# A change to a kernel

A Trainium2 kernel in raw Bass. Each change is traced through the code before it is run; then its result is given, and at the end why.

## The inputs

From the reference program:

~~~python
kernel_name = 'mk_xattn_ffn_d1_seqx_r8_e41e6f'
_drawn_inputs = setup_inputs
def setup_inputs(seed: int=0):
    np.random.seed(seed)
    _w = jnp.asarray
    def _rec_inputs():
        import jax
        import jax.numpy as jnp
        _rk = jax.random.key(seed)
        x = 7.22e-05 + 1 * jax.random.normal(jax.random.fold_in(_rk, 1), (32, 64, 256), jnp.float32)
        _lenS = 64 - jax.random.randint(jax.random.fold_in(_rk, 7), (32,), 0, max(1, 64 // 4) + 1, jnp.int32)
        _lenS2 = 64 - jax.random.randint(jax.random.fold_in(_rk, 8), (32,), 0, max(1, 64 // 4) + 1, jnp.int32)
        _ctx_2048P = jax.random.normal(jax.random.fold_in(_rk, 11), (32, 16, 256), jnp.float32)
        _ctx_2048c = jax.random.dirichlet(jax.random.fold_in(_rk, 511), 0.3 * jnp.ones((16,), jnp.float32), (32, 64))
        _ctx_2048t = jnp.einsum('bsk,bkd->bsd', _ctx_2048c, _ctx_2048P)
        _ctx_2048t = _ctx_2048t * jax.lax.rsqrt(jnp.mean(jnp.square(_ctx_2048t)) + 1e-12) * 0.953939
        ctx_2048 = 4.13588e-05 + 0.999923 * (_ctx_2048t + 0.3 * jax.random.normal(jax.random.fold_in(_rk, 611), (32, 64, 256), jnp.float32))
        return (x, ctx_2048)
    x, ctx_2048 = _rec_inputs()
    def _L0_xattn_setup():
        import jax, jax.numpy as jnp
        import numpy as np
        N_HEAD = 8
        key = jax.random.key(seed)
        k1, k2, k3 = jax.random.split(key, 3)
        b, d, m = (4, 128, 256)
        c, n = (128, 256)
        q = jax.random.normal(k1, (b, d, m), dtype=jnp.float32)
        k = jax.random.normal(k2, (d // d * b, d, n), dtype=jnp.float32).reshape(b, d, n)
        v = jax.random.normal(k3, (b, c, n), dtype=jnp.float32)
        return {'q': q, 'k': k, 'v': v}
    _L0_xattn_all = _L0_xattn_setup()
    _L0_xattn_in = {k: v for k, v in _L0_xattn_all.items() if k in ()}
    del _L0_xattn_all
    def _L0_ffn_setup():
        import jax, jax.numpy as jnp
        import numpy as np
        NUM_EXPERTS = 8
        TOP_K = 2
        EMB = 256
        MLP = 512
        B, S = (4, 128)
        key = jax.random.key(seed)
        ks = jax.random.split(key, 5)
        scale_x = 1.0
        return {'x': jax.random.normal(ks[0], (B, S, EMB), dtype=jnp.float32), 'gate_kernel': jax.random.normal(ks[1], (EMB, NUM_EXPERTS), dtype=jnp.float32) / np.sqrt(EMB), 'w0_kernel': jax.random.normal(ks[2], (NUM_EXPERTS, EMB, MLP), dtype=jnp.float32) / np.sqrt(EMB), 'w1_kernel': jax.random.normal(ks[3], (NUM_EXPERTS, EMB, MLP), dtype=jnp.float32) / np.sqrt(EMB), 'wo_kernel': jax.random.normal(ks[4], (NUM_EXPERTS, MLP, EMB), dtype=jnp.float32) / np.sqrt(MLP)}
    _L0_ffn_all = _L0_ffn_setup()
    _L0_ffn_in = {k: v for k, v in _L0_ffn_all.items() if k in ('gate_kernel', 'w0_kernel', 'w1_kernel', 'wo_kernel')}
    del _L0_ffn_all
    return {'x': x, 'ctx_2048': ctx_2048, 'L0_ffn_gate_kernel': _L0_ffn_in['gate_kernel'], 'L0_ffn_w0_kernel': _L0_ffn_in['w0_kernel'], 'L0_ffn_w1_kernel': _L0_ffn_in['w1_kernel'], 'L0_ffn_wo_kernel': _L0_ffn_in['wo_kernel']}
def setup_inputs(seed=0):
    import zlib
    import numpy as np
    out = dict(_drawn_inputs(seed))
    spreads = {}
    factors = {}
    for name, (base, spread) in spreads.items():
        noise = np.random.default_rng([zlib.crc32(name.encode()), seed]).standard_normal(out[name].shape)
        drawn = base * np.exp(spread * noise) if base else spread * noise
        out[name] = jnp.asarray(drawn.astype(out[name].dtype))
    for name, factor in factors.items():
        out[name] = (out[name] * factor).astype(out[name].dtype)
    return out
~~~

## The kernel

This version passes the check below. Parts that the changes do not touch are left out, as marked.

~~~python
import concourse.bass as bass
from concourse import mybir
from contextlib import ExitStack
def xattn_ffn_kernel(nc, x, ctx_in, gate_w, w0, w1, wo, out):
    f32 = mybir.dt.float32
    f16 = mybir.dt.float16
    bf16 = mybir.dt.bfloat16
    i32 = mybir.dt.int32
    u32 = mybir.dt.uint32
    ALU = mybir.AluOpType
    ACT = mybir.ActivationFunctionType
    AX = mybir.AxisListType
    P = 128
    B, S, M = x.shape
    HD = 8
    T = B * S // P
    ST = T // 2
    G = P // HD
    PAIRS = G // 2
    EPS = 1e-5
    SCALE = float(HD) ** -0.5
    QPARTS, KPARTS = 2, 3
    HR = QPARTS * KPARTS * HD
    MXP = 2
    ROWS = HR + MXP
    IMG = 64 + HR
    MXSCALE = 2.0 ** 14
    LEAD = 16
    TURN = 2
    STEPS = T * PAIRS
    PTN = 8
    EXPS = 3
    BW = 64
    SLOT_OF_Q = (1, 3, 2, 0)
    WINDOW = ((9, 36), (45, 63), (18, 45), (0, 9))
    E, _, F = w0.shape
    TOPK = 2
    KC, FC = M // P, F // P
    NT = B * S * TOPK // P + E - 1
    PAY = 3
    WSCALE = 2.0 ** 12
# ... lines 42 to 63 stand in the diff
            slots["logits", logits_at[t, p]] = len(slots)
    for n in range(ST - 2, UNITS):
        slots["rows", n] = len(slots)
        slots["logits", n] = len(slots)
    ctx = ExitStack()
    with ctx:
        def sb(name, shape, dt=f32):
            return ctx.enter_context(nc.sbuf_tensor(name, shape, dt))
        def sem(name):
            return ctx.enter_context(nc.semaphore(name))
        def tile_of(a, t):
            rows = a.rearrange("b r m -> (b r) m")[P * t:P * t + P]
            return rows.rearrange("(p hd) m -> hd p m", p=PAIRS)
        x_rows = x.rearrange("(s u c) r m -> s (c r) u m", u=2, c=2)
        q_img = nc.dram_tensor("q_img", [3, IMG, PAIRS * 2 * M], f16).ap()
        k_img = nc.dram_tensor("k_img", [3, IMG, PAIRS * 2 * M], bf16).ap()
        acc = nc.dram_tensor("acc", [ST, P, 2, 2 * M], f32).ap()
        rden = nc.dram_tensor("rden", [ST, G, 2 * M], f32).ap()
        xacc = out.rearrange("b r m -> (b r) m")
        ROW0 = 1
        xrow = nc.dram_tensor("xrow", [ROW0 + B * S, M], f32).ap()
        xacc_rows = xacc.rearrange("(s u p) m -> s p u m", u=2, p=P)
        xrow_rows = xrow[ROW0:ROW0 + B * S].rearrange("(s u p) m -> s p u m", u=2, p=P)
        q_sb = sb("q_sb", [P, T, M])
# ... lines 88 to 90 left out
        c_sb = wo_sb[:, 0:T, :]
# ... lines 92 to 105 left out
        normed = sb("normed", [P, 2, M])
        qpart = sb("qpart", [P, QPARTS, 2, M], f16)
        kpart = sb("kpart", [P, KPARTS, 2, M], bf16)
        Q = [sb(f"Q{i}", [P, PAIRS, 2, M], f16) for i in range(3)]
        K = [sb(f"K{i}", [P, PAIRS, 2, M], bf16) for i in range(3)]
        kc = sb("kc", [P, 2 * M], bf16)
        mx = sb("mx", [P, 2, 2, 2, PAIRS])
        mp = sb("mp", [P, 2, 2, 2, MXP, PAIRS], f16)
        mrow = sb("mrow", [2 * MXP * PAIRS, 2, M], f16)
# ... lines 115 to 140 left out
        gT = q_sb[:, 0:2].rearrange("p u (k m) -> p (u k) m", m=P)
        x2 = q_sb[:, 2:4]
# ... lines 143 to 151 left out
        last = Q[2].rearrange("p j u m -> p (j u m)").bitcast(f32).rearrange("p (a u m) -> p a u m", a=4, u=2)
        x_last, x2_last, inv_last, normed_last = (last[:, i] for i in range(4))
# ... lines 154 to 177 left out
        rest = q_sb.rearrange("p t m -> p (t m)").bitcast(f16)
# ... lines 179 to 191 left out
        x_in = [sem(f"x_in{i}") for i in range(ST)]
        c_in = [sem(f"c_in{i}") for i in range(ST)]
# ... lines 194 to 203 left out
        nbias_done = sem("nbias_done")
# ... lines 205 to 212 left out
        qk_in = [sem(f"qk_in{i}") for i in range(3)]
        max_full = sem("max_full")
        max_read = sem("max_read")
        mp_chain = sem("mp_chain")
        mp_done = sem("mp_done")
        ring_full = sem("ring_full")
        ring_read = sem("ring_read")
        mrow_in = [sem(f"mrow_in{i}") for i in range(2)]
        pv_full = sem("pv_full")
        pv_read = sem("pv_read")
        acc_out = sem("acc_out")
        den_in = sem("den_in")
        rd_done = sem("rd_done")
        rd_out = sem("rd_out")
        num_in = sem("num_in")
        prod_done = sem("prod_done")
        x2_done = sem("x2_done")
        x2_out = sem("x2_out")
        unperm_fill = sem("unperm_fill")
        unperm_full = sem("unperm_full")
        xl_in = sem("xl_in")
        x2l_done = sem("x2l_done")
        x2l_out = sem("x2l_out")
        x2g_out = sem("x2g_out")
        veps3_done = sem("veps3_done")
        rstd3_done = sem("rstd3_done")
        ln3_done = sem("ln3_done")
        onehot_done = sem("onehot_done")
        pay_done = sem("pay_done")
        pool_told = sem("pool_told")
        w_in = sem("w_in")
        gate_in = sem("gate_in")
        pool_waited = sem("pool_waited")
        zero_out = sem("zero_out")
        ln2 = sem("ln2")
        ln2_done = sem("ln2_done")
        row_out = sem("row_out")
        veps2_done = sem("veps2_done")
        rstd2_done = sem("rstd2_done")
        top_chain = sem("top_chain")
        top_done = sem("top_done")
        gap_done = sem("gap_done")
        tables = sem("tables")
        norm_in = sem("norm_in")
        norm_done = sem("norm_done")
        e2_done = sem("e2_done")
        count_done = sem("count_done")
# ... lines 260 to 282 left out
        def bank(key):
            return ring_ps[slots[key] % EXPS]
# ... lines 285 to 311 left out
        def _(sp):
            def store_stack(g, k_too=True):
                if g >= 3:
                    sp.wait_ge(qk_in[g % 3], g // 3 * 64)
                for img, part, split in ((k_img, kpart, k_split), (q_img, qpart, q_split))[not k_too:]:
                    sp.wait_ge(split, g + 1)
                    for h in range(2):
                        half = slice(64 * h, 64 * h + 64)
                        for a in range(QPARTS):
                            r = 64 * h + HR // 2 * a
                            dst = img[g % 3, r:r + HR // 2].rearrange("(b d) (p n) -> (d p) b n", d=HD, p=PAIRS)
                            if img is k_img:
                                src = part[half].rearrange("r b u m -> r b (u m)")
                            else:
                                src = part[half, a:a + 1].rearrange("r o u m -> r o (u m)").broadcast_to([64, KPARTS, 2 * M])
                            sp.dma_start(dst, src).then_inc(stack_out, 16)
            def load_qk(g):
                if g >= 3:
                    sp.wait_ge(ring_full, slots["exp", PAIRS * (2 * (g - 3) + 2) - 1, 1] + 1)
                else:
                    sp.wait_ge(img_fill, 96)
                sp.wait_ge(stack_out, (g + 1) * 128)
                for i in range(2):
                    pairs = slice(PAIRS // 2 * i, PAIRS // 2 * (i + 1))
# ... lines 336 to 347 stand in the diff
            def store_last_rows(n):
                i = n - (ST - 2)
                sp.wait_ge(ln3_done, i + 1)
                if i == 1:
                    sp.dma_start(xrow_rows[ST - 2], normed[:, :, :]).then_inc(row_out, 16)
                    sp.dma_start(xacc_rows[ST - 2], x2).then_inc(x2g_out, 16)
                else:
                    u = i // 2
                    sp.dma_start(xrow_rows[ST - 1][:, u, :], normed_last[:, u, :]).then_inc(row_out, 16)
                    sp.dma_start(xacc_rows[ST - 1][:, u, :], x2_last[:, u, :]).then_inc(x2l_out, 16)
            def store_acc(s):
                sp.wait_ge(pv_read, 2 * s + 2)
                sp.dma_start(acc[s].rearrange("r f n -> r (f n)"),
                             pvs.rearrange("p f u m -> p (f u m)")).then_inc(acc_out, 16)
            def load_den(s):
                sp.wait_ge(acc_out, (s + 1) * 16)
                if s > 0:
                    sp.wait_ge(rd_done, s)
                blocks = acc[s].rearrange("(j r) f n -> f r j n", j=4)
                for q in range(4):
                    r = (HD + 1) * q + HD if q < 3 else HD
                    sp.dma_start(den[32 * q:32 * q + 32, :], blocks[q // 3][r]).then_inc(den_in, 16)
            def load_num(s):
                if s > 0:
                    sp.wait_ge(x2_done, s)
                blocks = acc[s].rearrange("(j r) f n -> f j r n", j=4)
                for q in range(4):
                    r = (HD + 1) * q if q < 3 else 0
                    sp.dma_start(num[32 * q:32 * q + 32].rearrange("p u m -> p (u m)"),
                                 blocks[q // 3][:, r:r + HD]).then_inc(num_in, 16)
                sp.dma_start(xn[:, :, :], x_rows[s]).then_inc(num_in, 16)
            def store_rd(s):
                sp.wait_ge(rd_done, s + 1)
                sp.dma_start(rden[s].rearrange("g (c n) -> (g c) n", c=HD), rd[:, :]).then_inc(rd_out, 16)
            def load_rb(s):
                sp.wait_ge(rd_out, (s + 1) * 16)
                if s > 0:
                    sp.wait_ge(x2_done, s)
                sp.dma_start(rb.rearrange("p u m -> p (u m)"),
                             rden[s][:, None, :].broadcast_to([G, HD, 2 * M])).then_inc(num_in, 16)
            for t in range(6):
# ... lines 389 to 427 stand in the diff
                store_last_rows(n)
            sp.wait_ge(x2_out, (ST - 2) * 16)
            sp.wait_ge(x2g_out, 16)
            sp.wait_ge(x2l_out, 32)
            sp.wait_ge(y_out, NT * 16)
        @block.gpsimd
        def _(g):
            g.memset(mhalf[:, :], -0.5).then_inc(pool_fill, 1)
            g.memset(ident[:, :], 0.0).then_inc(pool_fill, 1)
            g.memset(identh[:, :], 0.0).then_inc(pool_fill, 1)
            g.wait_ge(pool_fill, 3)
            for m in (ident, identh):
                g.affine_select(out=m[:, :], in_=m[:, :], compare_op=ALU.not_equal, fill=1.0,
                                base=0, pattern=[[-1, P]], channel_multiplier=1).then_inc(consts, 1)
            def split_k(s):
                k = c_sb[:, 2 * s:2 * s + 2, :]
                g.wait_ge(c_in[s], 32)
                if s > 0:
                    g.wait_ge(stack_out, s * 128)
                g.tensor_copy(kpart[:, 0], k).then_inc(k_chain, 1)
# ... lines 448 to 453 left out
            def split_q(s):
                q = q_sb[:, 2 * s:2 * s + 2, :]
# ... lines 456 to 469 left out
            def residual_norm(s):
# ... lines 471 to 473 left out
                if s > 0:
                    g.wait_ge(row_out, s * 16)
                    g.wait_ge(ring_full, slots["rows", s - 1] + 1)
                for u in range(2):
                    last = g.tensor_scalar(normed[:, u, :], x2[:, u, :], mv2[:, u, 0:1], rstd2[:, u:u + 1],
# ... lines 479 to 522 left out
            def load_wo(e):
                if e < E // 2:
                    g.wait_ge(k_split, ST)
                    for m in range(ST):
                        g.wait_ge(ring_read, slots["v", m] + 1)
# ... lines 528 to 563 left out
                load_w1(e)
            for e in range(4):
                load_wo(e)
            g.wait_ge(norm_in, 1)
            g.tensor_tensor(norm[:, :], norm[:, :], mone[:, :], ALU.pow).then_inc(norm_done, 1)
            g.wait_ge(onehot_done, 1)
            for c in range(PAY):
                if c == 1:
                    g.wait_ge(pay_done, 1)
                g.tensor_tensor(told[:, c, 1], onehot_t[:, 1], pay[:, c, 1, :, None].broadcast_to([P, T, NT]),
                                ALU.mult).then_inc(pool_told, 1)
            def gather(sl):
                g.wait_ge(gidx_done, sl.t + 1)
                if sl.has(-2):
                    g.wait_ge(x_turned, sl.t - 1)
                g.sem_inc(pool_waited, 1)
                g.indirect_dma_start(gx[sl.par], None, xrow, bass.IndirectOffsetOnAxis(ap=gidx[sl.par][:, 0:1], axis=0)
                                     ).then_inc(gx_in[sl.par], 16)
            def scatter(sl):
                g.wait_ge(y_done, sl.t + 1)
                g.wait_ge(y_out, sl.t * 16)
                g.sem_inc(pool_waited, 1)
                g.indirect_dma_start(xacc, bass.IndirectOffsetOnAxis(ap=sidx[sl.par][:, 0:1], axis=0), y_sb[sl.par],
                                     None, compute_op=ALU.add).then_inc(y_out, 16)
            g.wait_ge(row_out, UNITS * 16)
            g.wait_ge(zero_out, 16)
            gather(Slots(0, 0))
            gather(Slots(0, 1))
            g.wait_ge(x2_out, (ST - 2) * 16)
            g.wait_ge(x2g_out, 16)
            g.wait_ge(x2l_out, 32)
            def experts(sl):
                if sl.has(2):
                    gather(sl.at(2))
                if sl.has(-1):
                    scatter(sl.at(-1))
            run_slots(g, experts)
        @block.scalar
        def _(a):
            def evac_v(g):
                ps = flat(bank(("v", g))).rearrange("p (b x) -> p b x", x=32)
                blocks = vT[:, 16 * g:16 * g + 16]
                first = blocks[:, :, 0:18].rearrange("p b (v w) -> p b v w", v=2)[:, :, :, 0:HD]
                second = blocks[:, :, 28:64].rearrange("p b (v w) -> p b v w", v=2)[:, :, :, HD:2 * HD]
                a.wait_ge(ring_full, slots["v", g] + 1)
                a.activation(first, ps[:, :, 0:16].rearrange("p b (v d) -> p b v d", d=HD), ACT.Copy)
                a.activation(second, ps[:, :, 16:32].rearrange("p b (v d) -> p b v d", d=HD),
                             ACT.Copy).then_inc(ring_read, 1)
            def evac_max(t):
                n = slots["max", t]
                a.wait_ge(ring_full, n + 1)
                if t >= 2:
# ... lines 616 to 621 stand in the diff
                a.activation(gT.rearrange("p k t -> p (k t)")[:, 0:w], flat(bank(("rows", m)))[:, 0:w],
                             ACT.Copy).then_inc(ring_read, 1)
            def evac_logits(m):
                a.wait_ge(ring_full, slots["logits", m] + 1)
                if m > 0:
                    a.wait_ge(top_done, m)
                n = len(unit_tiles[m])
                a.activation(lgs[:, 0:n, :], bank(("logits", m))[:, 0:n, 0:E], ACT.Copy).then_inc(ring_read, 1)
            def exp(i, h):
                key = ("exp", i, h)
                if h == 0 and i % 2 == 0 and i >= 4:
                    a.wait_ge(pv_full, 2 * (i // 2 - 2) + 2)
                a.wait_ge(ring_full, slots[key] + 1)
                a.activation(pt[:, (2 * i + h) % PTN, :, :], bank(key)[:, :, :], ACT.Exp, scale=SCALE).then_inc(ring_read, 1)
            def evac_pv(t):
                a.wait_ge(pv_full, 8 * (t + 1))
                if t % 2 == 0 and t >= 2:
                    a.wait_ge(acc_out, t // 2 * 16)
                a.activation(pvs[:, :, t % 2, :], pv_ps[:, :, :], ACT.Copy).then_inc(pv_read, 1)
            def normalise(t):
                a.activation(q_sb[:, t, :], q_sb[:, t, :], ACT.Identity, bias=nbias[:, t:t + 1],
                             scale=rstd[:, t:t + 1]).then_inc(qna_done, 1)
            for t in range(6):
                a.dma_start(c_sb[:, t, :], tile_of(ctx_in, t)).then_inc(c_in[t // 2], 16)
            a.wait_ge(kc_fill, 1)
            for k in range(3):
                for img, fill in ((k_img, kc), (q_img, kc.bitcast(f16))):
                    a.dma_start(img[k, HR:64].rearrange("r (p n) -> (r p) n", p=PAIRS), fill[:, :]).then_inc(img_fill, 16)
            for k in range(3):
                a.dma_start(K[k][IMG:IMG + MXP].rearrange("r p u m -> r (p u m)"), kc[0:16, :]).then_inc(kc_in, 16)
            a.wait_ge(k_split, 1)
            for h in range(2):
                for i in range(QPARTS):
                    r = 64 * h + HR // 2 * i
                    a.dma_start(k_img[0, r:r + HR // 2].rearrange("(b d) (p n) -> (d p) b n", d=HD, p=PAIRS),
                                kpart[64 * h:64 * h + 64].rearrange("r b u m -> r b (u m)")).then_inc(stack_out, 16)
# ... lines 658 to 675 stand in the diff
                exp(i, 0)
                exp(i, 1)
                if p == 1 and t > 0:
# ... lines 679 to 684 stand in the diff
                    evac_logits(logits_at[t, p])
            evac_pv(T - 1)
            for m in range(ST - 2, UNITS):
                evac_rows(m)
                evac_logits(m)
            a.wait_ge(gap_done, UNITS)
            a.activation(e2[:, :], gap[:, :], ACT.Exp).then_inc(e2_done, 1)
            def evac_x(sl):
                a.wait_ge(x_turned, sl.t + 1)
                if sl.has(-2):
                    a.wait_ge(h1_full, sl.t - 1)
                a.activation(xT[sl.par], ring_ps[1][:, 0, :], ACT.Copy).then_inc(xT_done, 1)
            def evac_inter(sl):
                a.wait_ge(inter_turned, sl.t + 1)
                if sl.has(-2):
                    a.wait_ge(y_full, sl.t - 1)
                a.activation(interT[sl.par], flat(ring_ps[0]), ACT.Copy).then_inc(interT_done, 1)
            evac_x(Slots(0, 0))
            def experts(sl):
                if sl.has(-1):
                    evac_inter(sl.at(-1))
# ... lines 706 to 714 left out
        def _(v):
            ln_count = [0]
            def ln1_stats(a, b):
                for t in range(a, b):
                    if t % 2 == 0:
                        v.wait_ge(x_in[t // 2], 32)
                    v.bn_stats(stats[:, t, :], q_sb[:, t, :]).then_inc(ln, 1)
# ... lines 722 to 728 left out
            def ln1_bias(a, b, n):
                v.wait_ge(rstd_done, n)
                v.scalar_tensor_tensor(nbias[:, a:b], mv[:, a:b, 0], -1.0, rstd[:, a:b],
                                       op0=ALU.mult, op1=ALU.mult).then_inc(nbias_done, 1)
# ... lines 733 to 740 left out
            for t in range(2):
                v.tensor_scalar(q_sb[:, t, :], q_sb[:, t, :], mv[:, t, 0:1], rstd[:, t:t + 1],
                                ALU.subtract, ALU.mult).then_inc(qn_done, 1)
            v.wait_ge(qn_done, 2)
            v.tensor_copy(qpart[:, 0], q_sb[:, 0:2, :]).then_inc(q_chain, 1)
            v.wait_ge(q_chain, 1)
            v.tensor_tensor(qpart[:, 1], q_sb[:, 0:2, :], qpart[:, 0], ALU.subtract).then_inc(q_split, 1)
# ... lines 748 to 752 left out
            def reduce(n):
                t, p = n // PAIRS, n % PAIRS
# ... lines 755 to 757 left out
            def parts(t):
                b = t % 2
                v.wait_ge(max_read, PAIRS * (t + 1))
                if t >= 2:
                    v.wait_ge(ring_full, slots["max", t - 2] + 1)
# ... lines 763 to 778 left out
            def choose(m):
                tiles = unit_tiles[m]
                n = len(tiles)
                v.wait_ge(ring_read, slots["logits", m] + 1)
                for u in range(n):
                    v.max(top[:, u, :], lgs[:, u, :]).then_inc(top_chain, 1)
                v.wait_ge(top_chain, top_before[m] + n)
                v.tensor_tensor(gap[:, tiles[0]:tiles[0] + n], top[:, 0:n, 1], top[:, 0:n, 0], ALU.subtract).then_inc(gap_done, 1)
                for u in range(n):
                    v.max_index(topi[:, u, :], top[:, u, :], lgs[:, u, :]).then_inc(top_chain, 1)
                v.wait_ge(top_chain, top_before[m] + 2 * n)
                v.tensor_copy(chosen[:, :, tiles[0]:tiles[0] + n],
                              topi[:, 0:n, 0:TOPK].rearrange("p u k -> p k u")).then_inc(top_done, 1)
            def recip(s):
                v.wait_ge(den_in, (s + 1) * 64)
                if s > 0:
                    v.wait_ge(rd_out, s * 16)
                v.reciprocal(rd[:, :], den[:, :]).then_inc(rd_done, 1)
            for i in range(-LEAD, STEPS - LEAD):
                t, p = i // PAIRS, i % PAIRS
                n = i + LEAD
# ... lines 800 to 815 stand in the diff
                op.then_inc(chain, 1)
                v.wait_ge(chain, links[0])
            def count(m, tiles):
                v.wait_ge(top_done, m + 1)
                a, n = tiles[0], len(tiles)
                then(v.tensor_tensor(A[:, :, a:a + n], chosen[:, :, a:a + n, None].broadcast_to([P, TOPK, n, E]),
                                     iota_e[:, None, None, :].broadcast_to([P, TOPK, n, E]), ALU.is_equal))
                then(v.tensor_tensor(cnt[:, a:a + n], A[:, 0, a:a + n], A[:, 1, a:a + n], ALU.add))
                for t in tiles:
                    at = tile_order.index(t)
                    if at + 1 < T:
                        then(v.tensor_tensor(before_t[:, tile_order[at + 1]], before_t[:, t], cnt[:, t], ALU.add))
                    else:
                        v.tensor_tensor(rowcount[:, :], before_t[:, t], cnt[:, t], ALU.add).then_inc(count_done, 1)
            def residual_last(u):
                v.wait_ge(unperm_full, 2 * u + 1)
                then(v.reciprocal(inv_last[:, u, :], max_ps[u][:, 1, 0, :]))
                v.wait_ge(unperm_full, 2 * u + 2)
                then(v.tensor_tensor(inv_last[:, u, :], max_ps[u][:, 0, 0, :], inv_last[:, u, :], ALU.mult))
                v.wait_ge(xl_in, 16)
                v.tensor_tensor(x2_last[:, u, :], inv_last[:, u, :], x_last[:, u, :], ALU.add).then_inc(x2l_done, 1)
                v.wait_ge(x2l_done, u + 1)
            def stats_last(x, a):
                n = len(x)
                for i in range(n):
                    then(v.bn_stats(stats3[:, a + i, :], x[i]))
                for i in range(n):
                    then(v.bn_aggr(mv3[:, a + i, :], stats3[:, a + i, :]))
                v.tensor_scalar(veps3[:, a:a + n], mv3[:, a:a + n, 1], EPS, None, ALU.add).then_inc(veps3_done, 1)
            def norm_last(out, x, a, n):
                v.wait_ge(rstd3_done, n)
                for i in range(len(x)):
                    last_op = v.tensor_scalar(out[i], x[i], mv3[:, a + i, 0:1], rstd3[:, a + i:a + i + 1],
                                              ALU.subtract, ALU.mult)
                last_op.then_inc(ln3_done, 1)
            rows_stats(ST - 3)
            v.wait_ge(tables, 7)
            v.wait_ge(k_split, ST)
            then(v.memset(before_t[:, 0], 0.0))
            for k in range(TOPK):
                then(v.tensor_copy(pay[:, 0, k, :], token1[:, :]))
# ... lines 857 to 867 stand in the diff
            v.tensor_tensor(x2, num[:, :, :], xn[:, :, :], ALU.add).then_inc(x2_done, 1)
            v.wait_ge(x2_done, ST - 1)
            x2_pair = [x2[:, u, :] for u in range(2)]
            stats_last(x2_pair, 0)
            norm_last([normed_last[:, 0, :]], [x2_last[:, 0, :]], 2, 1)
            v.wait_ge(row_out, (ST - 2) * 16)
            v.wait_ge(ring_full, slots["rows", ST - 3] + 1)
            norm_last([normed[:, u, :] for u in range(2)], x2_pair, 0, 2)
            residual_last(1)
            stats_last([x2_last[:, 1, :]], 3)
            choose(ST - 2)
            norm_last([normed_last[:, 1, :]], [x2_last[:, 1, :]], 3, 3)
            count(ST - 2, unit_tiles[ST - 2])
            choose(ST - 1)
            count(ST - 1, unit_tiles[ST - 1])
            choose(ST)
            count(ST, unit_tiles[ST])
            v.wait_ge(e2_done, 1)
            v.tensor_scalar(norm[:, :], e2[:, :], 1.0, None, ALU.add).then_inc(norm_in, 1)
            then(v.scalar_tensor_tensor(spare[:, :, :], cnt[:, :, :], 0.0,
# ... lines 888 to 987 left out
        def _(pe):
            def scores_max(n):
                t, p = n // PAIRS, n % PAIRS
                g, u = t // 2, t % 2
                if p == 0 and u == 0:
                    pe.wait_ge(qk_in[g % 3], (g // 3 + 1) * 64)
                if n >= 2:
                    pe.wait_ge(max_read, n - 1)
                for mt in range(2):
                    for h in range(2):
                        r = 64 * h
                        last = nc.tensor.matmul(max_ps[n % 2][:, h, mt, :],
                                                lhsT=Q[g % 3][r:r + HR, p, u, mt * P:(mt + 1) * P],
                                                rhs=K[g % 3][r:r + HR, p, u, :], start=True, stop=True)
                last.then_inc(max_full, 1)
            def free_ring(key):
                n = slots[key]
                if n >= EXPS:
                    pe.wait_ge(ring_read, n - EXPS + 1)
            def make_v(g):
                free_ring(("v", g))
                if g == 0:
                    pe.wait_ge(consts, 6)
                pe.wait_ge(c_in[g], 32)
                ps = flat(bank(("v", g)))
                for u in range(2):
                    for nt in range(2):
                        i = 2 * u + nt
                        last = nc.tensor.matmul(ps[:, i * P:(i + 1) * P], lhsT=c_sb[:, 2 * g + u, nt * P:(nt + 1) * P],
                                                rhs=perm[:, :], start=True, stop=True)
                last.then_inc(ring_full, 1)
            def turn_max(t):
                free_ring(("max", t))
                pe.wait_ge(mp_done, t + 1)
                for mt in range(2):
                    last = nc.tensor.transpose(bank(("max", t))[0:2 * MXP * PAIRS, 0, 64 * mt:64 * mt + 64].bitcast(f16),
                                               mp[:, t % 2, mt].rearrange("p h r j -> p (h r j)"), identh[:, :])
                last.then_inc(ring_full, 1)
            def turn_rows(m):
                free_ring(("rows", m))
                n = len(unit_tiles[m])
                if m < ST - 2:
                    rows_of = normed
                    pe.wait_ge(ln2_done, m + 1)
                else:
                    rows_of = (normed_last[:, 0:1], normed, normed_last[:, 1:2])[m - (ST - 2)]
# ... lines 1034 to 1039 left out
            def unpermute(u):
                if u == 0:
                    pe.wait_ge(unperm_fill, 8)
                    pe.wait_ge(max_read, STEPS)
# ... lines 1044 to 1049 left out
            def logits(m):
                free_ring(("logits", m))
                pe.wait_ge(ring_read, slots["rows", m] + 1)
                if m == 0:
                    pe.wait_ge(gate_in, 16)
                for u in range(len(unit_tiles[m])):
# ... lines 1056 to 1059 left out
            def scores_exp(i):
                t, p = i // PAIRS, i % PAIRS
                g, u = t // 2, t % 2
                free_ring(("exp", i, 1))
                if i == 0:
                    pe.wait_ge(kc_in, 48)
                if p == 0:
                    pe.wait_ge(mrow_in[u], (g + 1) * 32)
                for nt in range(2):
                    for h in range(2):
                        r = 64 * h
                        last = nc.tensor.matmul(bank(("exp", i, h))[:, nt, :],
                                                lhsT=K[g % 3][r:r + ROWS, p, u, nt * P:(nt + 1) * P],
                                                rhs=Q[g % 3][r:r + ROWS, p, u, :], start=True, stop=True)
                        if nt == 1:
                            last.then_inc(ring_full, 1)
            def pv(t, q, nt):
                if nt == 0:
                    pe.wait_ge(ring_read, slots["exp", PAIRS * t + 2 * q + 1, 1] + 1)
                    if q == 0 and t > 0:
                        pe.wait_ge(pv_read, t)
                for j in range(4):
                    lhsT = vblock(t, nt, j, q)
                    rows = WINDOW[q][1] - WINDOW[q][0]
                    last = nc.tensor.matmul(pv_ps[32 * j:32 * j + rows, q // 3, :], lhsT=lhsT,
# ... lines 1085 to 1090 stand in the diff
                    scores_exp(i)
                if p == TURN and 0 <= t + 1 < T:
# ... lines 1093 to 1100 stand in the diff
                if t >= 0 and p >= 2:
                    pv(t, (p - 2) // 2, p % 2)
                if p == 0 and t > 0:
                    pv(t - 1, 3, 0)
                    pv(t - 1, 3, 1)
                if (t, p) in rows_at:
                    turn_rows(rows_at[t, p])
                if (t, p) in logits_at:
                    logits(logits_at[t, p])
                if t == T - 1 and p == 3:
                    unpermute(0)
            pv(T - 1, 3, 0)
            pv(T - 1, 3, 1)
            unpermute(1)
            for m in range(ST - 2, UNITS):
                turn_rows(m)
                logits(m)
            pe.wait_ge(ring_read, slots["logits", UNITS - 1] + 1)
            pe.wait_ge(count_done, 1)
            pe.wait_ge(tables, 7)
            nc.tensor.matmul(y_ps[1][:, 0, 0:E], lhsT=tri[:, :], rhs=rowcount[:, :], start=True, stop=True)
# ... lines 1122 to 1208 left out
~~~

## The check

Each version is built for the chip and then run in the instruction-level simulator with its race detector on. The run must end, and the outputs must be finite and agree with the reference within bounds. A version can fail by a data race, a semaphore race, a deadlock, NaN or inf, wrong values, a read of memory that it has not written, or a refusal by the build. The simulator fills memory that was never written with NaN and refuses most reads of bytes that still belong to an earlier tile. The race detector takes semaphore waits and drains, with what follows from them, as order. Queue order serves between TensorE's matmuls and transposes, except in the row-tile case below; on another engine it does not order a compute instruction's write after an earlier compute instruction's read, whatever the distance. It also counts as data races, when nothing orders them, two engines on one PSUM bank and 32-partition quadrant, reads included; two matmuls from different row tiles of one tiling mode into one bank and quadrant; and two Pool instructions in which different Q7 cores both read or both write the same 16 partitions, the cores being counted from each operand's start partition. A wait on an engine's compute instruction covers its earlier compute instructions. Most reads of SBUF or PSUM bytes last written under another tensor's name are refused, padding included.

## Change 1, to the kernel above

~~~diff
--- before.py
+++ after.py
@@ -42,22 +42,26 @@
     W_LOADS = 3 * E
     UNITS = ST + 1
     unit_tiles = [(2 * m, 2 * m + 1) for m in range(ST - 2)] + [(T - 2,), (T - 4, T - 3), (T - 1,)]
-    rows_at = {(2 * m + 5, 1): m for m in range(ST - 3)}
-    logits_at = {(2 * m + 5, 3): m for m in range(ST - 3)}
-    rows_at[T - 2, 5] = ST - 3
-    logits_at[T - 2, 7] = ST - 3
+    rows_at = {(2 * m + 5, 6): m for m in range(ST - 3)}
+    logits_at = {(2 * m + 6, 0): m for m in range(ST - 3)}
+    rows_at[T - 1, 1] = ST - 3
+    logits_at[T - 1, 4] = ST - 3
+    V_EARLY = 3
+    v_at = {(2 * g - 4, 5): g for g in range(V_EARLY, ST)}
     tile_order = [t for tiles in unit_tiles for t in tiles]
     top_before = [2 * sum(len(tiles) for tiles in unit_tiles[:n]) for n in range(UNITS)]
     slots = {}
-    for g in range(ST):
+    for g in range(V_EARLY):
         slots["v", g] = len(slots)
-    for P_ in range(-LEAD, STEPS):
-        t, p = P_ // PAIRS, P_ % PAIRS
-        if P_ >= 0:
-            slots["exp", P_, 0] = len(slots)
-            slots["exp", P_, 1] = len(slots)
+    for i in range(-LEAD, STEPS):
+        t, p = i // PAIRS, i % PAIRS
+        if i >= 0:
+            slots["exp", i, 0] = len(slots)
+            slots["exp", i, 1] = len(slots)
         if p == TURN and 0 <= t + 1 < T:
             slots["max", t + 1] = len(slots)
+        if (t, p) in v_at:
+            slots["v", v_at[t, p]] = len(slots)
         if (t, p) in rows_at:
             slots["rows", rows_at[t, p]] = len(slots)
         if (t, p) in logits_at:
@@ -336,12 +340,6 @@
                     n = slice(PAIRS * M * i, PAIRS * M * (i + 1))
                     sp.dma_start(K[g % 3][0:IMG, pairs].rearrange("r p u m -> r (p u m)"), k_img[g % 3, :, n]).then_inc(qk_in[g % 3], 16)
                     sp.dma_start(Q[g % 3][0:IMG, pairs].rearrange("r p u m -> r (p u m)"), q_img[g % 3, :, n]).then_inc(qk_in[g % 3], 16)
-            def load_max(t):
-                sp.wait_ge(ring_read, slots["max", t] + 1)
-                for h in range(2):
-                    r = 64 * h + HR
-                    sp.dma_start(Q[t // 2 % 3][r:r + MXP, :, t % 2, :],
-                                 mrow[16 * h:16 * h + 16, t % 2, :]).then_inc(mrow_in[t % 2], 16)
             def store_rows(m):
                 sp.wait_ge(ln2_done, m + 1)
                 sp.dma_start(xrow_rows[m], normed[:, :, :]).then_inc(row_out, 16)
@@ -389,39 +387,35 @@
                 sp.dma_start(q_sb[:, t, :], tile_of(x, t)).then_inc(x_in[t // 2], 16)
             store_stack(0, False)
             load_qk(0)
-            sp.wait_ge(qk_in[0], 64)
-            for t in range(6, T):
-                sp.dma_start(q_sb[:, t, :], tile_of(x, t)).then_inc(x_in[t // 2], 16)
-            store_stack(1)
-            load_qk(1)
             sp.wait_ge(zero_fill, 1)
             sp.dma_start(xrow[ROW0 - 1:ROW0, :], zero[0:1, :]).then_inc(zero_out, 16)
             sp.dma_start(gate_sb[:, :, :], gate_w.rearrange("(k p) e -> p k e", p=P)).then_inc(gate_in, 16)
-            load_max(0)
+            store_stack(1)
+            load_qk(1)
+            for t in range(6, 10):
+                sp.dma_start(q_sb[:, t, :], tile_of(x, t)).then_inc(x_in[t // 2], 16)
+            for t in range(10, T):
+                sp.dma_start(q_sb[:, t, :], tile_of(x, t)).then_inc(x_in[t // 2], 16)
             store_stack(2)
             for t in range(T):
                 s, par = t // 2, t % 2
                 if par == 0:
                     if t >= 2:
                         store_acc(s - 1)
-                    load_max(t + 1)
+                    if s + 2 < ST:
+                        load_qk(s + 2)
                     if t >= 2:
                         load_den(s - 1)
                         load_num(s - 1)
-                    if s + 2 < ST:
-                        load_qk(s + 2)
                     if t == T - 2:
                         sp.wait_ge(ring_full, slots["exp", PAIRS * (T - 4) - 1, 1] + 1)
                         sp.dma_start(x_last, x_rows[ST - 1]).then_inc(xl_in, 16)
                 else:
+                    if t >= 3:
+                        store_rd(s - 1)
+                        load_rb(s - 1)
                     if t >= 5:
                         store_rows(s - 2)
-                    if t >= 3:
-                        store_rd(s - 1)
-                    if t + 1 < T:
-                        load_max(t + 1)
-                    if t >= 3:
-                        load_rb(s - 1)
                     if s + 3 < ST:
                         store_stack(s + 3)
             for n in range(ST - 2, UNITS):
@@ -616,6 +610,11 @@
                     a.wait_ge(mrow_in[t % 2], t // 2 * 32)
                 a.activation(mrow[:, t % 2, :], bank(("max", t))[0:2 * MXP * PAIRS, 0, 0:M // 2].bitcast(f16),
                              ACT.Copy).then_inc(ring_read, 1)
+                a.wait_ge(ring_read, n + 1)
+                for h in range(2):
+                    r = 64 * h + HR
+                    a.dma_start(Q[t // 2 % 3][r:r + MXP, :, t % 2, :],
+                                mrow[16 * h:16 * h + 16, t % 2, :]).then_inc(mrow_in[t % 2], 16)
             def evac_rows(m):
                 w = len(unit_tiles[m]) * M
                 a.wait_ge(ring_full, slots["rows", m] + 1)
@@ -658,18 +657,15 @@
             a.wait_ge(nbias_done, 1)
             for t in range(2, 4):
                 normalise(t)
-            a.wait_ge(qk_in[0], 64)
-            for t in range(6, T):
-                a.dma_start(c_sb[:, t, :], tile_of(ctx_in, t)).then_inc(c_in[t // 2], 16)
             a.wait_ge(nbias_done, 2)
             for t in range(4, 6):
                 normalise(t)
             a.wait_ge(v_fill, 4)
-            for m in range(ST):
+            for m in range(V_EARLY):
                 evac_v(m)
-            a.wait_ge(nbias_done, 3)
+            a.wait_ge(qk_in[0], 64)
             for t in range(6, T):
-                normalise(t)
+                a.dma_start(c_sb[:, t, :], tile_of(ctx_in, t)).then_inc(c_in[t // 2], 16)
             evac_max(0)
             for i in range(STEPS):
                 t, p = i // PAIRS, i % PAIRS
@@ -679,6 +675,11 @@
                     evac_pv(t - 1)
                 if p == TURN and t + 1 < T:
                     evac_max(t + 1)
+                if (t, p) in v_at:
+                    evac_v(v_at[t, p])
+                if 3 <= i < 3 + T - 6:
+                    a.wait_ge(nbias_done, 3)
+                    normalise(i + 3)
                 if (t, p) in rows_at:
                     evac_rows(rows_at[t, p])
                 if (t, p) in logits_at:
@@ -800,16 +801,16 @@
                 reduce(n)
                 if n % PAIRS == PAIRS - 1:
                     parts(n // PAIRS)
-                if n == 10:
+                if n == LEAD:
                     ln1_stats(6, T)
-                if n == 13:
+                if n == LEAD + 2:
                     ln1_bias(6, T, 4)
                 if t >= 3 and t % 2 == 1 and p == 2:
                     recip((t - 3) // 2)
                 if t >= 4 and t % 2 == 0 and p == 4:
                     rows_stats((t - 4) // 2)
-                if t >= 5 and t % 2 == 1 and p == 6:
-                    choose((t - 5) // 2)
+                if t >= 6 and t % 2 == 0 and p == 2:
+                    choose((t - 6) // 2)
             links = [0]
             def then(op):
                 links[0] += 1
@@ -857,11 +858,13 @@
             lead_e = E // 2
             for i in range(2):
                 then(v.memset(ends[i][:, 0:lead_e], 0.0))
+            choose(ST - 4)
+            count(ST - 4, range(T - 6))
             recip(ST - 2)
-            choose(ST - 3)
-            count(ST - 3, range(T - 4))
             residual_last(0)
             stats_last([x2_last[:, 0, :]], 2)
+            choose(ST - 3)
+            count(ST - 3, unit_tiles[ST - 3])
             v.wait_ge(num_in, (ST - 1) * 96)
             then(v.tensor_tensor(num[:, :, :], num[:, :, :], rb[:, :, :], ALU.mult))
             v.wait_ge(x2_out, (ST - 2) * 16)
@@ -1085,6 +1088,8 @@
                                             rhs=pt[:, (4 * q + j) % PTN, nt, :],
                                             start=(nt == 0 and q in (0, 3)), stop=(nt == 1 and q in (2, 3)))
                 last.then_inc(pv_full, 1)
+            for m in range(V_EARLY):
+                make_v(m)
             for i in range(-LEAD, STEPS):
                 t, p = i // PAIRS, i % PAIRS
                 if i >= 0:
@@ -1093,8 +1098,8 @@
                     turn_max(t + 1)
                 if i + LEAD < STEPS:
                     scores_max(i + LEAD)
-                if 0 <= i + LEAD - 2 < ST:
-                    make_v(i + LEAD - 2)
+                if (t, p) in v_at:
+                    make_v(v_at[t, p])
                 if i == 0:
                     pe.wait_ge(pv_fill, 1)
                     pe.wait_ge(v_fill, 4)
~~~

### Trace

1. Hunks in order.
 - Schedule tables: `rows_at`, `logits_at`, new `V_EARLY`, `v_at`; slot numbers of the three `ring_ps` banks.
 - SP: `load_max` removed.
 - SP body: the `qk_in[0]` wait dropped, x loads moved after `load_qk(1)`, `load_qk(s + 2)` and `load_rb` moved up, `store_rows` moved down.
 - ACT `evac_max`: a `ring_read` wait and the two mrow DMAs.
 - ACT prologue: three `evac_v`, context loads later, `normalise(6..15)` removed.
 - ACT loop: `evac_v`, and `normalise` at steps 3 to 12.
 - Vector loop: LN1 statistics at n = 16 and 18, `choose` at (even t, 2).
 - Vector tail: `choose`/`count` split between units 4 and 5.
 - PE: three early `make_v`, the others at `v_at`.

2. Constants: T = 16, ST = 8, PAIRS = 8, STEPS = 128, UNITS = 9, EXPS = 3. `v_at` is (2,5):3, (4,5):4, (6,5):5, (8,5):6, (10,5):7. Rows are at (5,6), (7,6), ..., (13,6), then (15,1); logits at (6,0), ..., (14,0), then (15,4).

3. Do slot order, PE order and ACT order agree? The slot loop gives exp 0, exp 1, max, v, rows, logits per step. PE runs `scores_exp`, `turn_max`, `make_v`, then `turn_rows` and `logits`. ACT runs `exp`, `exp`, `evac_max`, `evac_v`, `evac_rows`, `evac_logits`. The first numbers: v 0 to 2 are slots 0 to 2, max 0 is slot 3 (i = -6), exp(0,0) is 4. ACT evacuates v 0..2, max 0, then exp(0,0). All agree, and the slot total is unchanged.

4. Can a bank be overwritten too soon? `make_v(3)` follows exp(21,0) and exp(21,1); its slot n waits `ring_read >= n - 2`, which is exp(20,1) read. ACT reaches that without PE passing `make_v`, since exp(20,0) waits `pv_full` 18, an earlier quarter. The early v's have n < 3 and touch fresh banks. No bank has two engines or unordered row tiles in it.

5. Is V ready for `pv`? Tile 6 needs v 3, written at step 21; its `pv` waits `ring_read` past an exp slot of step 49 or later. Tile 14 needs v 7, step 85. `evac_v` writes only `vT[:, 16g:16g+16]`, so it overlaps no earlier tile's blocks.

6. Is `c_sb` still intact at step 85, being part of `wo_sb`? `load_wo` for e < 4 waits `ring_read, slots["v", m] + 1` for every m, and `slots["v", 7]` now names the late slot. `load_wo` is printed at Pool's end, after `load_w1`. Closed.

7. The mrow DMA: is the Copy finished before ACT's DMA reads `mrow`? `a.wait_ge(ring_read, n + 1)` counts ACT's own increments in slot order, so slot n is done. The Trainium skill says that same-engine program order is not enough for such a dependency, and the wait supplies it. Is `mrow` rewritten too early? `evac_max(t)` for t ≥ 2 waits `mrow_in[t % 2] >= t // 2 * 32`: both DMAs of tile t-2 complete, a full count as the DMA page requires.

8. Where does that DMA land? Q rows 48:50 and 112:114. `load_qk` writes 0:112, hence rows 48:50 also. For tile 2g, `scores_max` waited for all of `qk_in[g % 3]`; reduce, `parts`, `mp_done`, `turn_max` and `ring_full` carry that to ACT. In the other direction `load_qk(g)` waits `ring_full` of the last exp of group g-3, whose PE waited `mrow_in`. Both orders hold without the removed SP wait. `x_last` on Q[2] waits exp 95, the last step of group 5.

9. SP cycle test. t = 0: `load_qk(2)` needs `stack_out` 384, all issued. t = 1: `store_stack(3)` needs `q_split` 4, hence `normalise(6)`, `normalise(7)` at steps 3, 4. t = 2: `store_acc(0)` needs `pv_read` 2 (step 17), `load_qk(3)` needs exp 15, then den and num. t = 3: `store_rd(0)` needs recip(0) at (3,2). `scores_max` first needs group 3 at step 32.
 A middle trip: t = 5, `store_rd(1)` needs recip(1) at (5,2), `load_rb(1)` needs `x2_done` 1, `store_rows(0)` needs `ln2_done` 1 from the statistics at (4,4). t = 6: `load_num(2)` needs `x2_done` 2, whose inputs were issued at t = 4 and 5. No cycle in these.

10. LN1 for tiles 6 to 15. Vector at n = 16 needs `scores_max(16)`, hence `load_qk(1)`; SP issues x 6..15 directly after that with no wait. At n = 18 `ln1_bias` waits `rstd_done` 4, then `nbias_done` becomes 3, for which ACT waits at step 3. PE had only to reach step 2 for n = 18. `normalise(i + 3)` runs 6..15 at i = 3..12, so `qna_done` keeps its order. Could Pool need `rstd` 4 before it splits group 1? The Pool call order and the place of `v_fill` are left out; the printed waits do not show such a cycle.

11. ACT prologue: `c_sb` tiles 6+ are loaded after `evac_v(2)` and `qk_in[0] >= 64`. Early `make_v` needs only `c_in[0..2]` and `consts`; `load_qk(0)` needs the stacks and fills issued earlier. `make_v(3)` waits `c_in[3] >= 32` in any case.

12. Rows and logits. `turn_rows(0)` at (5,6) needs `ln2_done` 1, from statistics at (4,4). `residual_norm(1)` needs rows 0 and `row_out` 16, SP's t = 5. Is gT overwritten while PE reads it? `evac_logits(m-1)` waited for PE's logits before `evac_rows(m)`. `choose(0)` at (6,2) waits logits 0, read at (6,0); `evac_logits(1)` at (8,0) needs `top_done` 1.

13. The Vector loop ends at i = 111, so t ≤ 13: `choose` covers units 0 to 3 at t = 6, 8, 10, 12. The tail adds `choose(4)`, `count` over tiles 0..9, later `choose(5)` and `count` over (10, 11). With units 6, 7, 8 each tile is counted once, in `tile_order`.

14. Tail cycle? `rows_stats(5)` comes before `choose(4)` and lets rows 5 turn at (15,1). `choose(4)` raises `top_done` to 5, which `evac_logits(5)` at (15,4) wants. `residual_last(0)` needs `unpermute(0)` at (15,3), before logits 5. `choose(5)` follows. `recip(6)` precedes them and frees SP's `store_rd(6)` and `store_rows(5)`. No cycle.

15. Forecast: no fault follows from printed lines. The riskiest new access is the ACT-issued DMA from `mrow` into Q, closed by `a.wait_ge(ring_read, n + 1)` and by the `mrow_in` wait. The remaining doubt is Pool's unprinted order against the later LN1 statistics, which could only show as a hang.

Verdict before the run: it passes the check (chance of passing: 77 in 100).

### Result

The version failed with a semaphore race.

~~~text
SemaphoreRace: SP (I-344) increments semaphore 174:row_out from 96 to 112 and is not ordered after DVE (I-2306)'s wait for it >= 96, which can be met by SP (I-342) (incremented it to 96) and also by this update: on hardware the wait may pass after either.
~~~

## Trying a fix

`store_rows(5)` raises `row_out` to 96 (I-342); `store_last_rows(6)` raises it to 112 (I-344). Vector waits for 96, (ST - 2) * 16, only after the first `norm_last` has raised `ln3_done` to 1, all that SP awaits before I-344. So that increment follows neither the wait nor I-342's completion. The old SP order put `store_rd(6)`, `load_rb(6)` and its `rd_out` wait after `store_rows(5)`; those later transfers likely carried the order. The moved `store_rows(s - 2)` line, now last at t = 15, removed it. While the last row stores raise `row_out` too, SP must know that all 96 have arrived before it stores more rows. A wait before the last loop supplies that and keeps the new order; moving Vector's wait would delay `norm_last`. Earlier `store_rows` calls follow Pool's `row_out` waits through `ln2_done`.

~~~diff
--- before.py
+++ after.py
@@ -419,4 +419,5 @@
                     if s + 3 < ST:
                         store_stack(s + 3)
+            sp.wait_ge(row_out, (ST - 2) * 16)
             for n in range(ST - 2, UNITS):
                 store_last_rows(n)
~~~

The six row stores make exactly 96, and all are issued before the new wait, so it can be met without Vector passing its own. Every later `row_out` increment then follows the increments that Vector's wait counted, which closes the race. The wait takes no space and adds no cycle. A second fault behind the first, most likely in Pool's left-out order or in a buffer laid over `q_sb`, is the remaining risk. Chance of passing: 84 in 100.

The patched version passed the check.

The pass confirms that the race is gone with the wait on SP, and shows no second fault behind it; the patched version was not run on a chip. The patch cures the fault. It gives up any overlap of SP's last row stores with the first six. That `ln2_done` orders the earlier `store_rows` calls behind Pool's waits rests on left-out lines.

## Why change 1 failed

The rule behind the message: an increment that can also meet a wait must be ordered after that wait, or after the increments that it counted. Before the change, `load_rb(6)` came after `store_rows(5)`, and Vector awaits its `num_in` first: the likely protection.

A chip can be harmed (not run): the DMA page of the Trainium skill warns of in-flight DMAs sharing a semaphore. Vector could overwrite `normed` still being read.

The trace in hindsight. Step 1 recorded "`load_rb` moved up, `store_rows` moved down", but steps 9 and 14 tested that reordering only for cycles: recip(6) "frees SP's `store_rd(6)` and `store_rows(5)`. No cycle." Step 12 used `row_out` 16 for Pool and never reached Vector's `v.wait_ge(row_out, (ST - 2) * 16)`. It was assumed that a wait that can be met is a sound one.

The printed code showed that `store_rows` and `store_last_rows` both increment `row_out`, and that Vector raises `ln3_done` before its wait. Step 15's claim that no fault follows from printed lines is therefore false, and its remaining doubt, a hang in Pool's order, was misplaced. The bank order of step 4 holds.

To carry over. When instructions that increment semaphores are reordered, DMAs or others, list every wait for at least a count on those semaphores, find the increments that the wait did not count, and check that each is ordered after the wait or after the increments that the wait counted.
